# A change to a kernel

A Trainium2 kernel in raw Bass. Each change is traced through the code before it is run; then its result is given, and at the end why.

## The inputs

The reference program's inputs, by name, type and shape:

~~~text
x: float32 [8, 512, 512]
ctx_2048: float32 [8, 77, 1024]
mask_S_fk1: float32 [512]
mask_S_fk0: float32 [512]
L0_xattn_Wq: float32 [512, 1024]
L0_xattn_Wk: float32 [1024, 1024]
L0_xattn_Wv: float32 [1024, 1024]
L0_xattn_Wo: float32 [1024, 512]
L0_xattn_bo: float32 [512]
L0_xattn_token_indices_A: int32 [2]
L0_xattn_token_indices_B: int32 [2]
L1_xattn_wq: float32 [512, 512]
L1_xattn_wk: float32 [1024, 128]
L1_xattn_wv: float32 [1024, 128]
L1_xattn_wo: float32 [512, 512]
L1_xattn_norm_w: float32 [512]
L2_xattn_Wq: float32 [512, 1024]
L2_xattn_Wk: float32 [1024, 1024]
L2_xattn_Wv: float32 [1024, 1024]
L2_xattn_Wo: float32 [1024, 512]
L2_xattn_bo: float32 [512]
L2_xattn_token_indices_A: int32 [2]
L2_xattn_token_indices_B: int32 [2]
L3_xattn_wq: float32 [512, 512]
L3_xattn_wk: float32 [1024, 128]
L3_xattn_wv: float32 [1024, 128]
L3_xattn_wo: float32 [512, 512]
L3_xattn_norm_w: float32 [512]
~~~

## The kernel

This version passes the check below. Parts that the changes do not touch are left out, as marked.

~~~python
from collections import namedtuple
from contextlib import ExitStack
import concourse.bass as bass
from concourse import mybir
F32 = mybir.dt.float32
F32R = mybir.dt.float32r
I32 = mybir.dt.int32
ALU = mybir.AluOpType
ACT = mybir.ActivationFunctionType
AX_X = mybir.AxisListType.X
P = 128
B, TOK, D = 8, 512, 512
CTX, CW = 77, 1024
ROWS = B * CTX
KC = CW // P
XC = D // P
PAIRS = 2
GROUPS, GH = 4, 4
TILES = TOK // P
SC = GH * CTX
PART = 2048
BLK = 256
HALF = ROWS // 2
SUPPRESS, EPS = 20.0, 1e-5
VROWS = [min(P, ROWS - P * r) for r in range(-(-ROWS // P))]
class Kind:
    def __init__(self, name, heads_wide, kv_blocks, pieces, out_chunks):
        self.name = name
        self.Q = heads_wide
        self.blocks = kv_blocks
        self.pieces = pieces
        self.O = out_chunks
        self.DH = 128 * heads_wide // GH
        self.key_dmas = 2 if name == "A" else GH
TWICE = 2
REST_A, REST_B = 32, 64
PAIR = 2 * CTX
def value_pieces(outs):
    blocks, pieces = [], []
    if outs == 2:
        for m in range(2):
            first, rest = len(blocks), len(blocks) + 1
            blocks += [(m, m), (TWICE, m)]
            row = P - (PAIR - REST_A)
            pieces += [(2 * m, 0, CTX, first, 0, (0, 2)), (2 * m + 1, 0, P - CTX, first, CTX, (0, 2))]
            pieces += [(2 * m + 1, P - CTX, CTX, rest, REST_A * slot + row, parts)
                       for slot, parts in enumerate(((0, 1), (1, 2), (0, 1)))]
        return blocks, pieces
    blocks = [(0, 0), (1, 0), (TWICE, 0)]
    for n in range(2):
        for h in range(GH):
            lo, hi = max(h * CTX, n * P), min((h + 1) * CTX, n * P + P)
            if lo < hi:
                pieces.append((h, lo - h * CTX, hi - h * CTX, n, lo - n * P, (0, 2)))
    row, t0 = 2 * P - (SC - REST_B), 2 * P - (GH - 1) * CTX
    pieces += [(GH - 1, t0, CTX, TWICE, row, (0, 2)), (GH - 1, t0, CTX, TWICE, 64 + row, (0, 1))]
    return blocks, pieces
KIND_A = Kind("A", 2, *value_pieces(2), 8)
KIND_B = Kind("B", 1, *value_pieces(1), 4)
RING = 3
UNITS = B * GROUPS
NU = 4 * UNITS
BATCHES = 4 * B
STEPS = NU + 2
SPLIT_AT = ((0, 1), (2, 3), (), ())
SQUARE_AT = ((0, 1), (2,), (3,), ())
QUARTER = PART // 4
WEIGHTS = [("woA0", 0, 2, (0, 0, 1, 1)), ("woA1", 0, 3, (2, 2, 3, 3)),
# ... lines 69 to 72 left out
PIECES = [(name, p, part, c, at[c]) for name, p, part, at in WEIGHTS for c in range(4)]
def kind(u):
    return KIND_B if u // UNITS % 2 else KIND_A
def part_of_queries(layer):
    return (0, 0, 2, 2)[layer]
def part_of_outputs(layer):
    return (2, 1, 0, 3)[layer]
class Plan:
# ... lines 81 to 95 left out
    def late(self, s):
        found = self.projections(s) if s >= 0 else []
        return found[-1:] if s < NU and kind(s).name == "B" else []
    def projections(self, s):
        found = []
        for gb in range(max(0, s // GROUPS - 3), min(BATCHES - 1, s // GROUPS + 1)):
            layer, b = divmod(gb, B)
            for m in range(XC):
                at = GROUPS * gb + 5
                if layer % 2 and b < B - 1:
                    at += m
                elif layer == 1:
                    at += m // 2
                if at == s:
                    found.append((gb, m))
        return found
    def gathered(self, u):
        return u - UNITS * (u // (2 * UNITS)) + 1
    def rest_later(self, u):
        return kind(u).name == "A" and u + 2 < NU and kind(u + 2).name == "A"
    def biased(self, u, t):
        return TILES * (u - UNITS * (u // (2 * UNITS))) + t + 1
    def stats_at(self, s):
        gb = (s + 1) // GROUPS
        return gb if (s + 1) % GROUPS == 0 and gb < BATCHES and gb // B % 2 else None
    def split(self, s):
        gb = s // GROUPS + 1
        return [(gb, k) for k in SPLIT_AT[s % GROUPS]] if 1 <= gb < BATCHES else []
    def squared(self, s):
        gb = s // GROUPS + 1
        return [(gb, k) for k in SQUARE_AT[s % GROUPS]] if 1 <= gb < BATCHES else []
    def pieces(self, s):
        return [n for n, piece in enumerate(PIECES) if piece[4] == s]
    def b_batch(self, gb):
        return gb % B + B * (gb // (2 * B))
    def batch_before(self, gb):
        return gb - 1 if gb % B else gb - B - 1
    def square_count(self, gb, k):
        return XC * self.b_batch(gb) + k + 1
    def sums_before(self, gb, k):
        return (XC - 1) * self.b_batch(gb) + max(k - 1, 0)
    def keys_count(self, u):
        return 16 * sum(kind(v).key_dmas for v in range(u % 2, u + 1, 2))
    def vals_count(self, u):
        return 16 * sum(len(kind(v).pieces) for v in range(u % 2, u + 1, 2))
    def keys_zeroed(self, u):
        return 2 * (u // UNITS) + u % 2 + 1 if u % UNITS < 2 else 0
    def vals_zeroed(self, u):
        return 2 * (u // UNITS) + u % 2 + 1 if u % UNITS < 2 else 0
    def weights_ready(self, what, layer):
        names = {"q": ("wqA1", "wqB"), "o": ("woA1", "woB")}[what]
        found = [n for n, piece in enumerate(PIECES) if piece[1] == layer // 2 and piece[0] == names[layer % 2]]
        return found[-1] + 1 if found else 0
    def scaled_before(self, n):
        return sum(piece[0] == "wqB" for piece in PIECES[:n + 1])
    def part_free(self, n):
        def queried(u):
            return "q", self.q[("q", u, kind(u).Q - 1)] + 1
        def projected(layer):
            return "acc", self.acc[("proj", B * layer + B - 1, XC - 1)] + 1
        i, c = divmod(n, 4)
        if i < 2 or c:
            return None
        return {2: queried(UNITS - 3), 3: queried(UNITS - 1), 4: projected(0), 5: projected(0),
                6: queried(2 * UNITS - 1), 7: projected(1), 8: queried(3 * UNITS - 3), 9: queried(3 * UNITS - 1)}[i]
def three_passes(pe, out, weights, moving, start, stop):
    pe.matmul(out, weights[0], moving[0], start=start, stop=False)
    pe.matmul(out, weights[0], moving[1], start=False, stop=False)
    return pe.matmul(out, weights[1], moving[0], start=False, stop=stop)
class Lasting:
    def __init__(self, nc, ctx):
        def sb(name, shape, dt):
            return ctx.enter_context(nc.sbuf_tensor(name, shape, dt))
        self.w_s = sb("w_s", [P, 4, 2, PART], F32R)
        self.x_s = sb("x_s", [P, 2, 2, XC, TOK], F32R)
        self.ident = sb("ident", [P, P], F32)
        self.mean_w = sb("mean_w", [P, 1], F32)
        self.mhalf = sb("mhalf", [P, TILES], F32)
        self.bias_s = sb("bias_s", [P, PAIRS, TILES, CTX], F32)
        self.bo = sb("bo", [P, PAIRS, XC], F32)
        self.nw = sb("nw", [P, PAIRS, XC], F32)
Context = namedtuple("Context", "sync scalar vector gpsimd tensor late_lo k_lo all_drained k_stored v_stored chain chain_end "
                                "all_keys all_vals wide_keys wide_vals")
def context_part(nc, ctx, lasting, ctxT, kvw, k_scr, v_scr, k1_scr, v1_scr, x_in, wqA, boA, normB, masks, tokens,
                  token_words):
    NJ = PAIRS * GROUPS + 1
    assert NJ == B + 1
    early = ExitStack()
    def sb(name, shape, dt):
        return early.enter_context(nc.sbuf_tensor(name, shape, dt))
    def sem(name):
        return ctx.enter_context(nc.semaphore(name))
# ... lines 188 to 191 left out
    v_out = sb("v_out", [P, len(VROWS), 2, BLK], F32R)
    banks = [early.enter_context(nc.psum_tensor(f"ctx_bank{i}", [P, 512], F32)) for i in range(8)]
# ... lines 194 to 209 left out
    k_stored, v_stored = sem("k_stored"), sem("v_stored")
# ... lines 211 to 213 left out
    NV = len(VROWS)
    FULL = sum(r == P for r in VROWS)
    def late_parts(n):
        if n == 0:
            return [x_s[:, 0, h].rearrange("p k n -> p (k n)") for h in range(2)]
        return [w_A[:, n - 1, h] for h in range(2)]
    def keys_stored(j):
        return 64 * j
    def vals_stored(j):
        return 32 * j
# ... lines 224 to 269 left out
        def split_weights(slot, j):
            if j:
                act.wait_ge(w_loaded[slot], 16 * (j + slot))
                if slot == 0:
                    act.wait_ge(k_mm, 4 * j)
                else:
                    act.wait_ge(v_mm, NV * j)
            else:
                act.wait_ge(w_loaded[slot], 16)
            act.activation(w_s[:, slot, 0], w_raw[:, slot], ACT.Copy).then_inc(w_hi[slot], 1)
        def drain_keys(n, j):
            m, h = n // 2, n % 2
            act.wait_ge(k_mm, 4 * j + n + 1)
            if n == 0 and j:
                act.wait_ge(k_stored, keys_stored(j))
            act.activation(k_out[:, m, 0, h * HALF:(h + 1) * HALF], banks[n][:, 0:HALF], ACT.Copy)\
               .then_inc(k_hi, 1)
        def drain_values(r, j):
            act.wait_ge(v_mm, NV * j + r + 1)
            if r == 0 and j:
                act.wait_ge(v_stored, vals_stored(j))
            act.activation(v_out[0:VROWS[r], r, 0], banks[4 + r % 4][0:VROWS[r], 0:BLK], ACT.Copy)\
               .then_inc(v_hi, 1)
        def split_late(n):
            act.wait_ge(late_loaded[n], 16)
            act.activation(late_parts(n)[0], w_raw[:, n % 2], ACT.Copy).then_inc(late_hi, 1)
# ... lines 296 to 317 left out
        def split_weights(slot, j):
            dve.wait_ge(w_hi[slot], j + slot)
            dve.tensor_tensor(w_s[:, slot, 1], w_raw[:, slot], w_s[:, slot, 0].bitcast(F32), ALU.subtract)\
               .then_inc(w_lo[slot], 1)
        def drain_keys(n, j):
            m, h = n // 2, n % 2
            dve.wait_ge(k_hi, 4 * j + n + 1)
            dve.tensor_tensor(k_out[:, m, 1, h * HALF:(h + 1) * HALF], banks[n][:, 0:HALF],
                              k_out[:, m, 0, h * HALF:(h + 1) * HALF].bitcast(F32), ALU.subtract)\
               .then_inc(k_lo, 1)
        def drain_values(r, j):
            dve.wait_ge(v_hi, NV * j + r + 1)
            dve.tensor_tensor(v_out[0:VROWS[r], r, 1], banks[4 + r % 4][0:VROWS[r], 0:BLK],
                              v_out[0:VROWS[r], r, 0].bitcast(F32), ALU.subtract).then_inc(v_lo, 1)
        def split_late(n):
            hi, lo = late_parts(n)
            dve.wait_ge(late_hi, n + 1)
            dve.tensor_tensor(lo, w_raw[:, n % 2], hi.bitcast(F32), ALU.subtract).then_inc(late_lo, 1)
# ... lines 336 to 345 left out
        def link(ins):
            links[0] += 1
            ins.then_inc(chain, 1)
            dve.wait_ge(chain, links[0])
# ... lines 350 to 384 left out
    def gpsimd(pool):
        pool.wait_ge(ctx_lo, KC)
        pool.memset(ctx_raw[:, 0:3], 0.0).then_inc(cleared, 1)
        pool.memset(ident[:, :], 0.0).then_inc(consts, 1)
        pool.memset(mean_w[:, :], KIND_B.DH / D).then_inc(consts, 1)
        pool.memset(mhalf[:, :], -0.5).then_inc(consts, 1)
        pool.wait_ge(consts, 3)
        pool.wait_ge(cleared, 1)
        pool.affine_select(out=ident[:, :], in_=ident[:, :], compare_op=ALU.not_equal, fill=1.0, base=0,
                           pattern=[[-1, P]], channel_multiplier=1).then_inc(consts, 1)
        pool.iota(iota_t, [[1, CTX]], base=0, channel_multiplier=0,
                  allow_small_or_imprecise_dtypes=True).then_inc(consts, 1)
    def tensor(pe):
        def keys(n, k):
            m, h = n // 2, n % 2
            mm = three_passes(pe, banks[n][:, 0:HALF],
                              [w_s[:, 0, s, BLK * k + m * P:BLK * k + m * P + P] for s in range(2)],
                              [ctx_s[:, s, k, h * HALF:(h + 1) * HALF] for s in range(2)],
                              k == 0, k == KC - 1)
            if k == KC - 1:
                mm.then_inc(k_mm, 1)
        def values(r, j):
            if NV * j + r >= 4:
                pe.wait_ge(v_lo, NV * j + (1 if r == 4 else 0))
            for k in range(KC):
                mm = three_passes(pe, banks[4 + r % 4][0:VROWS[r], 0:BLK],
                                  [ctx_s[:, s, k, r * P:r * P + VROWS[r]] for s in range(2)],
                                  [w_s[:, 1, s, BLK * k:BLK * (k + 1)] for s in range(2)],
                                  k == 0, k == KC - 1)
            mm.then_inc(v_mm, 1)
# ... lines 415 to 434 left out
def whole_block(nc, lasting, context_args, x_in, stream, k_scr, v_scr, k1_scr, v1_scr, wqA, woA, wqB, woB):
    with ExitStack() as ctx:
        def sb(name, shape, dt):
            return ctx.enter_context(nc.sbuf_tensor(name, shape, dt))
        def sem(name):
            return ctx.enter_context(nc.semaphore(name))
        context = context_part(nc, ctx, lasting, *context_args)
# ... lines 442 to 446 left out
        rinv = sb("rinv", [P, 2, 4 * GH], F32)
        ms = sb("ms", [P, 2, TILES], F32)
        rstd = sb("rstd", [P, 2, TILES], F32)
        o_s = sb("o_s", [P, 2, 8, TOK], F32R)
        xsq = sb("xsq", [P, TOK], F32)
        x_power = sb("x_power", [P, TOK], F32)
        rest = sb("rest", [P, TILES, P], F32)
        sb("unused", [P, 384], F32)
        q_s = sb("q_s", [P, 2, 2, 2, TOK], F32R)
        prob = sb("prob", [P, 2, TILES, SC], F32)
        pT_s = sb("pT_s", [P, 6, TOK], F32R)
        x_back = sb("x_back", [P, XC, TOK], F32)
        stage = sb("stage", [P, 2, QUARTER], F32)
        w_s, x_s, ident, mean_w, mhalf = lasting.w_s, lasting.x_s, lasting.ident, lasting.mean_w, lasting.mhalf
        bias_s, bo, nw = lasting.bias_s, lasting.bo, lasting.nw
        def bank(name):
            return ctx.enter_context(nc.psum_tensor(name, [P, 512], F32))
        q_bank = [bank("q_bank0"), bank("q_bank1")]
        s_bank = [bank("s_bank0"), bank("s_bank1")]
        t_bank = [bank("t_bank0"), bank("t_bank1")]
# ... lines 467 to 471 left out
        vals_loaded = [sem("vals_loaded0"), sem("vals_loaded1")]
        x_hi, x_lo, x_sq, x_power_sem = map(sem, ("x_hi", "x_lo", "x_sq", "x_power_sem"))
        q_mm, q_hi, q_out = map(sem, ("q_mm", "q_hi", "q_out"))
        s_mm, s_max, s_sub = map(sem, ("s_mm", "s_max", "s_sub"))
        s_opened, s_biased = sem("s_opened"), sem("s_biased")
        p_exp, p_sum, p_inv, p_norm = map(sem, ("p_exp", "p_sum", "p_inv", "p_norm"))
        p_gathered, rest_zeroed = sem("p_gathered"), sem("rest_zeroed")
        t_mm, t_hi, t_lo = map(sem, ("t_mm", "t_hi", "t_lo"))
        acc_mm, o_hi, acc_out = map(sem, ("acc_mm", "o_hi", "acc_out"))
        rstd_ready, end_mm, end_out = sem("rstd_ready"), sem("end_mm"), sem("end_out")
        w_loaded = [sem("w_loaded0"), sem("w_loaded1")]
        w_scaled, w_hi, w_lo = map(sem, ("w_scaled", "w_hi", "w_lo"))
        keys_zeroed, vals_zeroed = sem("keys_zeroed"), sem("vals_zeroed")
        plan = Plan()
        def after(eng, semaphore, value):
            if value > 0:
                eng.wait_ge(semaphore, value)
        def o_chunk(u, m):
            b = u // GROUPS % B
            return u % GROUPS * 2 + m if kind(u).name == "A" else b % 2 * 4 + u % GROUPS
        ends = [q_bank[0], q_bank[1], s_bank[0], s_bank[1]]
        def front(gb, k):
            return XC * (gb - 1) + k
        block = ctx.enter_context(nc.Block())
        @block.sync
        def _(sp):
            def load_front(gb, k):
                n = front(gb, k)
                if n >= RING:
                    before = divmod(n - RING, XC)
                    sp.wait_ge(x_lo, n - RING + 1)
                    if kind(GROUPS * (before[0] + 1)).name == "B":
                        sp.wait_ge(x_sq, plan.square_count(before[0] + 1, before[1]))
                src = x_in if gb < B else stream
                sp.dma_start(x_front[:, n % RING], src[gb % B][:, k]).then_inc(front_loaded[n % RING], 16)
            def load_back(gb, m):
                if gb:
                    sp.wait_ge(stored[m], 16 * gb)
                src = x_in if gb < B else stream
                sp.dma_start(x_back[:, m], src[gb % B][:, m]).then_inc(back_loaded[m], 16)
            def load_keys(u):
                g, slot, b, p = u % GROUPS, u % 2, u // GROUPS % B, u // (2 * UNITS)
                if u >= 2:
                    sp.wait_ge(s_mm, TILES * (u - 2) + TILES)
                after(sp, keys_zeroed, plan.keys_zeroed(u))
                if kind(u).name == "A":
# ... lines 518 to 527 left out
            def load_vals(u):
                g, slot, b, p, w = u % GROUPS, u % 2, u // GROUPS % B, u // (2 * UNITS), kind(u).DH
                if u >= 2:
                    sp.wait_ge(acc_mm, plan.acc[("pv", u - 2, kind(u - 2).Q - 1)] + 1)
                after(sp, vals_zeroed, plan.vals_zeroed(u))
                vals = vals_s[:, slot].bitcast(F32)
                for h, t0, t1, blk, row, (first, last) in kind(u).pieces:
                    src = (v_scr[4 * p + g, b, t0:t1, first:last, w * h:w * h + w] if kind(u).name == "A"
                           else v1_scr[p, b, t0:t1, first:last, w * g:w * g + w])
                    col = w * h % P
                    sp.dma_start(vals[row:row + t1 - t0, blk, 0:last - first, col:col + w], src)\
                      .then_inc(vals_loaded[slot], 16)
            def load_weights(n):
                if n >= 2:
                    sp.wait_ge(w_lo, n - 1)
                name, p, _, c, _ = PIECES[n]
                src = {"wqA1": lambda: wqA[p, 1], "wqA0": lambda: wqA[p, 0], "woA0": lambda: woA[p, 0],
                       "woA1": lambda: woA[p, 1], "wqB": lambda: wqB[p], "woB": lambda: woB[p]}[name]()
                sp.dma_start(stage[:, n % 2], src[:, QUARTER * c:QUARTER * (c + 1)]).then_inc(w_loaded[n % 2], 16)
            def store(gb, m):
                sp.wait_ge(acc_out, plan.acc[("proj", gb, m)] + 1)
                sp.dma_start(stream[gb % B][:, m], x_back[:, m]).then_inc(stored[m], 16)
            def begin(part):
                if part == 0:
                    sp.wait_ge(context.k_stored, context.wide_keys)
                    sp.wait_ge(context.v_stored, context.wide_vals)
                    sp.wait_ge(keys_zeroed, 2)
                    load_keys(0)
# ... lines 556 to 558 left out
                elif part < 3:
                    sp.wait_ge(vals_zeroed, 2)
                    load_vals(part - 1)
                else:
# ... lines 563 to 567 left out
            for s in range(STEPS):
                if s == 0:
                    sp.wait_ge(context.k_stored, context.all_keys)
                    sp.wait_ge(context.v_stored, context.all_vals)
                for n in plan.pieces(s - 1):
                    if n + 2 < len(PIECES):
# ... lines 574 to 596 left out
        def _(pe):
            def scores(u, t):
                slot, out, tok = u % 2, s_bank[t % 2], slice(t * P, t * P + P)
                if kind(u).name == "A":
                    pe.wait_ge(s_biased, plan.biased(u, t))
                    keys = keys_s[:, slot].rearrange("q (c h n) -> q c h n", c=2, h=2)
                    for c in range(2):
                        if t == 0:
                            pe.wait_ge(q_out, plan.q[("q", u, c)] + 1)
                            if c == 0:
                                pe.wait_ge(keys_loaded[slot], plan.keys_count(u))
                        cols = out[:, 2 * CTX * c:2 * CTX * (c + 1)]
                        pe.matmul(cols, q_s[:, slot, 0, c, tok], keys[:, c, 0], start=False, stop=False,
                                  skip_group_check=True)
                        yield
                        pe.matmul(cols, q_s[:, slot, 0, c, tok], keys[:, c, 1], start=False, stop=False,
                                  skip_group_check=True)
                        yield
                        mm = pe.matmul(cols, q_s[:, slot, 1, c, tok], keys[:, c, 0], start=False, stop=c == 1,
                                       skip_group_check=True)
                        if c == 1:
                            mm.then_inc(s_mm, 1)
                        yield
                else:
                    pe.wait_ge(s_sub, TILES * u + t - 1)
                    if t == 0:
                        pe.wait_ge(q_out, plan.q[("q", u, 0)] + 1)
                        pe.wait_ge(keys_loaded[slot], plan.keys_count(u))
                    keys = keys_s[:, slot].rearrange("q (h n) -> q h n", h=2)
                    three_passes(pe, out[:, 0:SC], [q_s[:, slot, h, 0, tok] for h in range(2)],
                                 [keys[:, h] for h in range(2)], True, True).then_inc(s_mm, 1)
                    yield
# ... lines 629 to 655 left out
            def turn(u, n):
# ... lines 657 to 660 left out
                if n == TWICE and a:
                    pe.wait_ge(p_gathered, plan.gathered(u))
                for t in range(TILES):
                    base = PAIR * n if a else P * n
                    if n < TWICE:
                        rows, p = P, prob[:, u % 2, t, base:base + P]
                    else:
                        rows, p = (P, rest[:, t]) if a else (64, prob[:, u % 2, t, SC - REST_B:SC])
                    mm = pe.transpose(t_bank[(3 * u + n) % 2][0:rows, t * P:t * P + P], p, ident[:, :])
                mm.then_inc(t_mm, 1)
            def values(u):
                pe.wait_ge(vals_loaded[u % 2], plan.vals_count(u))
                if u == 0:
                    pe.wait_ge(rest_zeroed, 1)
                for m in range(kind(u).Q):
                    item = plan.acc[("pv", u, m)]
                    after(pe, acc_out, item - 1)
                    out = acc_bank[item % 2][:, :]
                    mine = [i for i, (_, o) in enumerate(kind(u).blocks) if o == m]
                    for i in mine:
                        n = kind(u).blocks[i][0]
                        pe.wait_ge(t_lo, 3 * u + n + 1)
                        v = [vals_s[:, u % 2, i, h] for h in range(2)]
                        terms = [(v[0], 2 * n), (v[0], 2 * n + 1), (v[1], 2 * n)]
                        if n == TWICE:
                            terms = [(v[0], 2 * n + m)] if kind(u).name == "A" else [(v[0], 2 * n), (v[1], 2 * n)]
                        for w, part in terms:
                            mm = pe.matmul(out, w, pT_s[:, part], start=i == mine[0] and part == 2 * n and w is v[0],
                                           stop=i == mine[-1] and w is terms[-1][0] and part == terms[-1][1])
                            if i == mine[-1] and w is terms[-1][0] and part == terms[-1][1]:
                                mm.then_inc(acc_mm, 1)
                            yield
            def project(gb, m):
# ... lines 694 to 699 left out
                Q = kind(u).Q
                for k in range(kind(u).O):
                    if m == 0 and k >= kind(u).O - Q:
                        pe.wait_ge(acc_out, plan.acc[("pv", last, k - (kind(u).O - Q))] + 1)
                    w = [w_s[:, base + k // 4, h, 512 * (k % 4) + m * P:512 * (k % 4) + m * P + P] for h in range(2)]
                    mm = three_passes(pe, acc_bank[item % 2][:, :], w,
# ... lines 706 to 708 left out
            def finish(ks):
                u = NU - GROUPS
                base = part_of_outputs(3)
                for k in ks:
                    pe.wait_ge(acc_out, plan.acc[("pv", u + k, 0)] + 1)
                    for m in range(XC):
                        if k == 0:
                            if m < 2:
                                pe.wait_ge(q_out, len(plan.q))
                            else:
                                pe.wait_ge(s_sub, TILES * NU)
                        w = [w_s[:, base, h, 512 * k + m * P:512 * k + m * P + P] for h in range(2)]
                        mm = three_passes(pe, ends[m][:, :], w, [o_s[:, h, o_chunk(u + k, 0)] for h in range(2)],
# ... lines 722 to 724 left out
            def stats(gb):
                item = plan.q[("stats", gb)]
                out = q_bank[item % 2]
                after(pe, q_out, item - 1)
                pe.wait_ge(x_power_sem, plan.sums_before(gb, XC))
                for t in range(TILES):
                    mm = pe.matmul(out[:, t:t + 1], x_power[:, t * P:t * P + P], mean_w[:, :],
                                   start=t == 0, stop=t == TILES - 1, skip_group_check=True)
                mm.then_inc(q_mm, 1)
            def run(work, n):
                for _ in range(n):
                    next(work, None)
            def beside(small, large, n):
                for i in range(6):
                    next(small, None)
                    run(large, n * (i + 1) // 6 - n * i // 6)
            context.tensor(pe)
            pe.wait_ge(context.k_lo, context.all_drained)
            pe.wait_ge(context.late_lo, 3)
            for i in range(2):
                mm = pe.matmul(s_bank[i][:, 0:SC], x_s[:, 0, 0, 0, 0:P], x_s[:, 0, 0, 0, 0:SC], start=True, stop=True)
                mm.then_inc(s_opened, 1)
            run(queries(0), 24)
            for s in range(STEPS):
                q = queries(s + 1) if s + 1 < NU else iter(())
                v = values(s - 2) if 0 <= s - 2 < NU else iter(())
                a = s < NU and kind(s).name == "A"
                def turned(n):
                    if 0 <= s - 1 < NU:
                        turn(s - 1, n)
                if a:
                    half = 12 if kind(s + 1).name == "A" else 6
                    beside(scores(s, 0), q, half)
                    beside(scores(s, 1), q, half)
                    beside(scores(s, 2), v, 4)
                    turned(0)
                    beside(scores(s, 3), v, 4)
                    turned(1)
                    turned(2)
                    for gb, m in plan.projections(s):
                        project(gb, m)
                    if plan.stats_at(s) is not None:
                        stats(plan.stats_at(s))
# ... lines 768 to 797 left out
        def _(act):
            def split_x(gb, k):
                n = front(gb, k)
                act.wait_ge(front_loaded[n % RING], 16 * (n // RING + 1))
                if gb >= 2:
                    act.wait_ge(q_mm, plan.q[("q", GROUPS * gb - 5, kind(GROUPS * gb - 5).Q - 1)] + 1)
                act.activation(x_s[:, gb % 2, 0, k], x_front[:, n % RING], ACT.Copy).then_inc(x_hi, 1)
            def square_x(gb, k):
                n = front(gb, k)
                act.wait_ge(front_loaded[n % RING], 16 * (n // RING + 1))
                if k == 0:
                    if plan.b_batch(gb) >= 1:
                        act.wait_ge(q_mm, plan.q[("stats", plan.batch_before(gb))] + 1)
                    act.activation(x_power[:, :], x_front[:, n % RING], ACT.Square).then_inc(x_sq, 1)
                else:
                    after(act, x_power_sem, plan.sums_before(gb, k))
                    act.activation(xsq[:, :], x_front[:, n % RING], ACT.Square).then_inc(x_sq, 1)
            def bias(u, t):
                if u >= NU or kind(u).name == "B":
                    return
                if u == 0 and t < 2:
                    act.wait_ge(s_opened, t + 1)
                after(act, s_sub, TILES * u + t - 1)
                act.activation(s_bank[t % 2][:, 0:SC].rearrange("q (h n) -> q h n", h=GH),
                               bias_s[:, u // (2 * UNITS), t].unsqueeze(1).broadcast_to([P, GH, CTX]), ACT.Copy)\
                    .then_inc(s_biased, 1)
            def exps(u, half):
                if kind(u).name == "A":
                    act.wait_ge(s_sub, TILES * u + 2 * half + 2)
                    act.activation(prob[:, u % 2, 2 * half:2 * half + 2], prob[:, u % 2, 2 * half:2 * half + 2],
                                   ACT.Exp, scale=float(KIND_A.DH) ** -0.5).then_inc(p_exp, 1)
                    return
                gb = u // GROUPS
                if half == 0:
                    act.wait_ge(rstd_ready, plan.b_batch(gb) + 1)
                for t in range(2 * half, 2 * half + 2):
                    act.wait_ge(s_sub, TILES * u + t + 1)
                    e = act.activation(prob[:, u % 2, t], prob[:, u % 2, t], ACT.Exp, scale=rstd[:, gb % 2, t:t + 1])
                e.then_inc(p_exp, 1)
            def split_q(u):
                for m in range(kind(u).Q):
                    item = plan.q[("q", u, m)]
                    act.wait_ge(q_mm, item + 1)
                    if m == 0 and u >= 2:
                        act.wait_ge(s_mm, TILES * (u - 2) + TILES)
                    act.activation(q_s[:, u % 2, 0, m], q_bank[item % 2][:, :], ACT.Copy).then_inc(q_hi, 1)
                    yield
            def split_t(u, n):
                if u == 0 and n == 0:
                    act.wait_ge(context.v_stored, context.all_vals)
                act.wait_ge(t_mm, 3 * u + n + 1)
                if n == TWICE and kind(u).name == "A":
                    for m in range(2):
                        e = act.activation(pT_s[0:64, 2 * n + m], t_bank[(3 * u + n) % 2][64 * m:64 * m + 64, :],
                                           ACT.Copy)
                    e.then_inc(t_hi, 1)
                    return
                rows = 64 if n == TWICE else P
                act.activation(pT_s[0:rows, 2 * n], t_bank[(3 * u + n) % 2][0:rows, :], ACT.Copy).then_inc(t_hi, 1)
            def split_o(u, m):
                item = plan.acc[("pv", u, m)]
                act.wait_ge(acc_mm, item + 1)
                act.activation(o_s[:, 0, o_chunk(u, m)], acc_bank[item % 2][:, :], ACT.Copy).then_inc(o_hi, 1)
            def split_weights(n):
                name, _, part, c, _ = PIECES[n]
                free = plan.part_free(n)
                act.wait_ge(w_loaded[n % 2], 16 * (n // 2 + 1))
                if name == "wqB":
                    act.wait_ge(w_scaled, plan.scaled_before(n))
                if free:
                    act.wait_ge({"q": q_mm, "acc": acc_mm}[free[0]], free[1])
                act.activation(w_s[:, part, 0, QUARTER * c:QUARTER * (c + 1)], stage[:, n % 2], ACT.Copy).then_inc(w_hi, 1)
            context.scalar(act)
            bias(0, 0)
# ... lines 872 to 874 left out
            for s in range(STEPS):
                q = split_q(s + 1) if s + 1 < NU else iter(())
                pv = kind(s - 2).Q if 0 <= s - 2 < NU else 0
                def turned(n):
                    if 0 <= s - 1 < NU:
                        split_t(s - 1, n)
                def fresh_x():
                    for gb, k in plan.split(s):
                        split_x(gb, k)
                    for gb, k in plan.squared(s):
                        if kind(GROUPS * gb).name == "B":
                            square_x(gb, k)
                def weights():
                    for n in plan.pieces(s):
                        split_weights(n)
                if s < NU and kind(s).name == "A":
# ... lines 891 to 898 left out
                    bias(s + 1, 0)
                    weights()
                    if pv:
                        split_o(s - 2, pv - 1)
                    turned(1)
                    bias(s + 1, 1)
                    exps(s, 1)
                    turned(2)
                    fresh_x()
                else:
                    if s < NU:
                        exps(s, 0)
                        exps(s, 1)
                    bias(s + 1, 0)
# ... lines 913 to 923 left out
        def _(dve):
            def tile_scores(u, t):
                slot = u % 2
                scored = s_bank[t % 2][:, 0:SC].rearrange("q (h n) -> q h n", h=GH)
                top = mx[:, slot, GH * t:GH * t + GH]
                dve.wait_ge(s_mm, TILES * u + t + 1)
                dve.tensor_reduce(top, scored, AX_X, ALU.max).then_inc(s_max, 1)
                if t == 0 and u >= 2:
                    dve.wait_ge(t_mm, 3 * (u - 2) + 3)
                dve.wait_ge(s_max, TILES * u + t + 1)
                dve.tensor_tensor(prob[:, slot, t].rearrange("q (h n) -> q h n", h=GH), scored,
                                  top.unsqueeze(2).broadcast_to([P, GH, CTX]), ALU.subtract).then_inc(s_sub, 1)
            def rest_q(u):
                for m in range(kind(u).Q):
                    item = plan.q[("q", u, m)]
                    dve.wait_ge(q_hi, plan.q_splits[("q", u, m)] + 1)
                    dve.tensor_tensor(q_s[:, u % 2, 1, m], q_bank[item % 2][:, :], q_s[:, u % 2, 0, m].bitcast(F32),
                                      ALU.subtract).then_inc(q_out, 1)
                    yield
            def rest_t(u, n):
                dve.wait_ge(t_hi, 3 * u + n + 1)
                if n == TWICE and kind(u).name == "A":
                    for m in range(2):
                        e = dve.tensor_tensor(pT_s[64:64 + REST_A, 2 * n + m],
                                              t_bank[(3 * u + n) % 2][64 * m:64 * m + REST_A, :],
                                              pT_s[0:REST_A, 2 * n + m].bitcast(F32), ALU.subtract)
                    e.then_inc(t_lo, 1)
                elif n == TWICE:
                    dve.tensor_tensor(pT_s[64:P, 2 * n], t_bank[(3 * u + n) % 2][0:64, :],
                                      pT_s[0:64, 2 * n].bitcast(F32), ALU.subtract).then_inc(t_lo, 1)
                else:
                    dve.tensor_tensor(pT_s[:, 2 * n + 1], t_bank[(3 * u + n) % 2][:, :], pT_s[:, 2 * n].bitcast(F32),
                                      ALU.subtract).then_inc(t_lo, 1)
            def rest_o(u, m):
                item, c = plan.acc[("pv", u, m)], o_chunk(u, m)
                dve.wait_ge(o_hi, plan.o_splits[("pv", u, m)] + 1)
                dve.tensor_tensor(o_s[:, 1, c], acc_bank[item % 2][:, :], o_s[:, 0, c].bitcast(F32), ALU.subtract)\
                   .then_inc(acc_out, 1)
            def denominators(u):
                slot = u % 2
                dve.wait_ge(p_exp, 2 * u + 2)
                dve.tensor_reduce(sums[:, slot], prob[:, slot].rearrange("q t (h n) -> q (t h) n", h=GH),
                                  AX_X, ALU.add).then_inc(p_sum, 1)
                dve.wait_ge(p_sum, u + 1)
                dve.reciprocal(rinv[:, slot], sums[:, slot]).then_inc(p_inv, 1)
            def mean_squares(gb):
                item = plan.q[("stats", gb)]
                dve.wait_ge(q_mm, item + 1)
                dve.tensor_scalar(ms[:, gb % 2], q_bank[item % 2][:, 0:TILES], EPS * KIND_B.DH, None, ALU.add)\
                   .then_inc(q_out, 1)
            def add_result(gb, m):
                item, p = plan.acc[("proj", gb, m)], gb // (2 * B)
                dve.wait_ge(acc_mm, item + 1)
                dve.wait_ge(back_loaded[m], 16 * (gb + 1))
                out, here = acc_bank[item % 2][:, :], x_back[:, m]
                if kind(GROUPS * gb).name == "A":
                    dve.scalar_tensor_tensor(out=here, in0=out, scalar=bo[:, p, m:m + 1], in1=here,
                                             op0=ALU.add, op1=ALU.add).then_inc(acc_out, 1)
                else:
                    dve.tensor_tensor(here, out, here, ALU.add).then_inc(acc_out, 1)
            context.vector(dve)
            for _ in rest_q(0):
                pass
            dve.wait_ge(context.k_stored, context.all_keys)
            for s in range(STEPS):
                q = rest_q(s + 1) if s + 1 < NU else iter(())
                pv = kind(s - 2).Q if 0 <= s - 2 < NU else 0
                def turned(n):
                    if 0 <= s - 1 < NU:
                        rest_t(s - 1, n)
                if s < NU and kind(s).name == "A":
                    tile_scores(s, 0)
                    if s >= 2 and plan.rest_later(s - 2):
                        rest_t(s - 2, TWICE)
                    for gb, m in plan.late(s - 1):
                        add_result(gb, m)
                    next(q, None)
                    tile_scores(s, 1)
                    next(q, None)
                    tile_scores(s, 2)
                    if pv == 2:
                        rest_o(s - 2, 0)
                    turned(0)
                    tile_scores(s, 3)
                    turned(1)
                    if pv:
                        rest_o(s - 2, pv - 1)
                    denominators(s)
                    if s >= 1 and not plan.rest_later(s - 1):
                        rest_t(s - 1, TWICE)
                    for gb, m in plan.projections(s):
                        add_result(gb, m)
                    if plan.stats_at(s) is not None:
                        mean_squares(plan.stats_at(s))
                else:
                    if s < NU:
# ... lines 1020 to 1037 left out
            for m in range(XC):
                dve.wait_ge(end_mm, m + 1)
                dve.wait_ge(back_loaded[m], 16 * BATCHES)
                dve.tensor_tensor(x_back[:, m], ends[m][:, :], x_back[:, m], ALU.add).then_inc(end_out, 1)
        @block.gpsimd
        def _(pool):
            def rest_x(gb, k):
                n = front(gb, k)
                pool.wait_ge(x_hi, n + 1)
                pool.tensor_tensor(x_s[:, gb % 2, 1, k], x_front[:, n % RING], x_s[:, gb % 2, 0, k].bitcast(F32),
                                   ALU.subtract).then_inc(x_lo, 1)
            def add_square(gb, k):
                pool.wait_ge(x_sq, plan.square_count(gb, k))
                after(pool, x_power_sem, plan.sums_before(gb, k))
                pool.tensor_tensor(x_power[:, :], x_power[:, :], xsq[:, :], ALU.add).then_inc(x_power_sem, 1)
            def scale_weights(n):
                _, p, _, c, _ = PIECES[n]
                pool.wait_ge(w_loaded[n % 2], 16 * (n // 2 + 1))
                pool.tensor_scalar(stage[:, n % 2], stage[:, n % 2], nw[:, p, c:c + 1], None, ALU.mult)\
                    .then_inc(w_scaled, 1)
            def rest_weights(n):
                _, _, part, c, _ = PIECES[n]
                here = slice(QUARTER * c, QUARTER * (c + 1))
                pool.wait_ge(w_hi, n + 1)
                pool.tensor_tensor(w_s[:, part, 1, here], stage[:, n % 2], w_s[:, part, 0, here].bitcast(F32),
                                   ALU.subtract).then_inc(w_lo, 1)
            def normalise(u):
                slot = u % 2
                pool.wait_ge(p_inv, u + 1)
                view = prob[:, slot].rearrange("q t (h n) -> q (t h) n", h=GH)
                pool.tensor_tensor(view, view, rinv[:, slot].unsqueeze(2).broadcast_to([P, TILES * GH, CTX]),
                                   ALU.mult).then_inc(p_norm, 1)
                if kind(u).name == "A":
                    pool.wait_ge(p_norm, u + 1)
                    if u % UNITS:
                        pool.wait_ge(t_mm, 3 * u)
                    twice = rest[:, :, :].rearrange("q t (w d n) -> q t w d n", w=2, d=2)
                    ends = prob[:, slot].rearrange("q t (w n) -> q t w n", w=2)[:, :, :, PAIR - REST_A:PAIR]
                    for copy in range(2):
                        ins = pool.tensor_copy(twice[:, :, :, copy], ends)
                    ins.then_inc(p_gathered, 1)
            def root(gb):
                pool.wait_ge(q_out, plan.q[("stats", gb)] + 1)
                pool.tensor_tensor(rstd[:, gb % 2], ms[:, gb % 2], mhalf[:, :], ALU.pow).then_inc(rstd_ready, 1)
            context.gpsimd(pool)
            pool.wait_ge(context.chain, context.chain_end)
            for slot in range(2):
                pool.memset(keys_s[:, slot].bitcast(F32), 0.0).then_inc(keys_zeroed, 1)
            for slot in range(2):
                pool.memset(vals_s[:, slot].bitcast(F32), 0.0).then_inc(vals_zeroed, 1)
            pool.wait_ge(vals_zeroed, 2)
            pool.wait_ge(context.v_stored, context.all_vals)
            pool.memset(pT_s[64 + REST_A:P, 2 * TWICE:2 * TWICE + 2].bitcast(F32), 0.0).then_inc(rest_zeroed, 1)
            pool.wait_ge(rest_zeroed, 1)
            for s in range(STEPS):
                def weights():
                    for n in plan.pieces(s):
                        rest_weights(n)
                a = s < NU and kind(s).name == "A"
                for n in plan.pieces(s):
                    if PIECES[n][0] == "wqB":
                        scale_weights(n)
                if s < NU:
                    if s + 2 < NU and kind(s + 2) is not kind(s):
                        pool.wait_ge(s_mm, TILES * s + TILES)
                        pool.memset(keys_s[:, s % 2].bitcast(F32), 0.0).then_inc(keys_zeroed, 1)
                    if s >= 2 and kind(s) is not kind(s - 2):
                        pool.wait_ge(acc_mm, plan.acc[("pv", s - 2, kind(s - 2).Q - 1)] + 1)
                        pool.memset(vals_s[:, s % 2].bitcast(F32), 0.0).then_inc(vals_zeroed, 1)
                    if a:
                        weights()
# ... lines 1109 to 1118 left out
def build(nc, words):
    def dram(name, shape, dt=F32, kind="ExternalInput"):
        return nc.dram_tensor(name, shape, dt, kind=kind).ap()
# ... lines 1122 to 1130 left out
    v_scr = dram("v_scr", (PAIRS * GROUPS, ROWS, 2, BLK), kind="Internal")
    k1_scr = dram("k1_scr", (PAIRS, B, P, 2, CTX), kind="Internal")
    v1_scr = dram("v1_scr", (PAIRS, ROWS, 2, P), kind="Internal")
# ... lines 1134 to 1143 left out
def kernel(**inputs):
# ... lines 1145 to 1147 left out
    def arr(name):
        return np.asarray(inputs[name])
    def by_channel(w, chunks):
        return w.reshape(chunks, P, -1).transpose(1, 0, 2)
    def blocks(w):
        return by_channel(w, KC).reshape(P, KC, -1, BLK).transpose(2, 0, 1, 3)
# ... lines 1154 to 1160 left out
    two = lambda name, pair: np.stack([arr(f"{l}_xattn_{name}") for l in pair])
    A, BB = ("L0", "L2"), ("L1", "L3")
# ... lines 1163 to 1186 left out
~~~

## The check

Each version is built for the chip and then run in the instruction-level simulator with its race detector on. The run must end, and the outputs must be finite and agree with the reference within bounds. A version can fail by a data race, a semaphore race, a deadlock, NaN or inf, wrong values, a read of memory that it has not written, or a refusal by the build. The simulator fills memory that was never written with NaN and refuses most reads of bytes that still belong to an earlier tile.

## Change 1, to the kernel above

~~~diff
--- before.py
+++ after.py
@@ -41,19 +41,18 @@
         for m in range(2):
             first, rest = len(blocks), len(blocks) + 1
             blocks += [(m, m), (TWICE, m)]
-            row = P - (PAIR - REST_A)
-            pieces += [(2 * m, 0, CTX, first, 0, (0, 2)), (2 * m + 1, 0, P - CTX, first, CTX, (0, 2))]
-            pieces += [(2 * m + 1, P - CTX, CTX, rest, REST_A * slot + row, parts)
-                       for slot, parts in enumerate(((0, 1), (1, 2), (0, 1)))]
+            row = REST_A * m + P - (PAIR - REST_A)
+            pieces += [(2 * m, 0, CTX, first, 0, 2), (2 * m + 1, 0, P - CTX, first, CTX, 2),
+                       (2 * m + 1, P - CTX, CTX, rest, row, 2), (2 * m + 1, P - CTX, CTX, rest, 64 + row, 1)]
         return blocks, pieces
     blocks = [(0, 0), (1, 0), (TWICE, 0)]
     for n in range(2):
         for h in range(GH):
             lo, hi = max(h * CTX, n * P), min((h + 1) * CTX, n * P + P)
             if lo < hi:
-                pieces.append((h, lo - h * CTX, hi - h * CTX, n, lo - n * P, (0, 2)))
+                pieces.append((h, lo - h * CTX, hi - h * CTX, n, lo - n * P, 2))
     row, t0 = 2 * P - (SC - REST_B), 2 * P - (GH - 1) * CTX
-    pieces += [(GH - 1, t0, CTX, TWICE, row, (0, 2)), (GH - 1, t0, CTX, TWICE, 64 + row, (0, 1))]
+    pieces += [(GH - 1, t0, CTX, TWICE, row, 2), (GH - 1, t0, CTX, TWICE, 64 + row, 1)]
     return blocks, pieces
 KIND_A = Kind("A", 2, *value_pieces(2), 8)
 KIND_B = Kind("B", 1, *value_pieces(1), 4)
@@ -111,8 +110,6 @@
         return found
     def gathered(self, u):
         return u - UNITS * (u // (2 * UNITS)) + 1
-    def rest_later(self, u):
-        return kind(u).name == "A" and u + 2 < NU and kind(u + 2).name == "A"
     def biased(self, u, t):
         return TILES * (u - UNITS * (u // (2 * UNITS))) + t + 1
     def stats_at(self, s):
@@ -450,11 +447,11 @@
         o_s = sb("o_s", [P, 2, 8, TOK], F32R)
         xsq = sb("xsq", [P, TOK], F32)
         x_power = sb("x_power", [P, TOK], F32)
-        rest = sb("rest", [P, TILES, P], F32)
+        rest = sb("rest", [P, TILES, 2 * REST_A], F32)
         sb("unused", [P, 384], F32)
         q_s = sb("q_s", [P, 2, 2, 2, TOK], F32R)
         prob = sb("prob", [P, 2, TILES, SC], F32)
-        pT_s = sb("pT_s", [P, 6, TOK], F32R)
+        pT_s = sb("pT_s", [P, 5, TOK], F32R)
         x_back = sb("x_back", [P, XC, TOK], F32)
         stage = sb("stage", [P, 2, QUARTER], F32)
         w_s, x_s, ident, mean_w, mhalf = lasting.w_s, lasting.x_s, lasting.ident, lasting.mean_w, lasting.mhalf
@@ -475,7 +472,7 @@
         s_mm, s_max, s_sub = map(sem, ("s_mm", "s_max", "s_sub"))
         s_opened, s_biased = sem("s_opened"), sem("s_biased")
         p_exp, p_sum, p_inv, p_norm = map(sem, ("p_exp", "p_sum", "p_inv", "p_norm"))
-        p_gathered, rest_zeroed = sem("p_gathered"), sem("rest_zeroed")
+        p_gathered = sem("p_gathered")
         t_mm, t_hi, t_lo = map(sem, ("t_mm", "t_hi", "t_lo"))
         acc_mm, o_hi, acc_out = map(sem, ("acc_mm", "o_hi", "acc_out"))
         rstd_ready, end_mm, end_out = sem("rstd_ready"), sem("end_mm"), sem("end_out")
@@ -531,11 +528,11 @@
                     sp.wait_ge(acc_mm, plan.acc[("pv", u - 2, kind(u - 2).Q - 1)] + 1)
                 after(sp, vals_zeroed, plan.vals_zeroed(u))
                 vals = vals_s[:, slot].bitcast(F32)
-                for h, t0, t1, blk, row, (first, last) in kind(u).pieces:
-                    src = (v_scr[4 * p + g, b, t0:t1, first:last, w * h:w * h + w] if kind(u).name == "A"
-                           else v1_scr[p, b, t0:t1, first:last, w * g:w * g + w])
+                for h, t0, t1, blk, row, parts in kind(u).pieces:
+                    src = (v_scr[4 * p + g, b, t0:t1, 0:parts, w * h:w * h + w] if kind(u).name == "A"
+                           else v1_scr[p, b, t0:t1, 0:parts, w * g:w * g + w])
                     col = w * h % P
-                    sp.dma_start(vals[row:row + t1 - t0, blk, 0:last - first, col:col + w], src)\
+                    sp.dma_start(vals[row:row + t1 - t0, blk, 0:parts, col:col + w], src)\
                       .then_inc(vals_loaded[slot], 16)
             def load_weights(n):
                 if n >= 2:
@@ -665,13 +662,11 @@
                     if n < TWICE:
                         rows, p = P, prob[:, u % 2, t, base:base + P]
                     else:
-                        rows, p = (P, rest[:, t]) if a else (64, prob[:, u % 2, t, SC - REST_B:SC])
+                        rows, p = 64, rest[:, t] if a else prob[:, u % 2, t, SC - REST_B:SC]
                     mm = pe.transpose(t_bank[(3 * u + n) % 2][0:rows, t * P:t * P + P], p, ident[:, :])
                 mm.then_inc(t_mm, 1)
             def values(u):
                 pe.wait_ge(vals_loaded[u % 2], plan.vals_count(u))
-                if u == 0:
-                    pe.wait_ge(rest_zeroed, 1)
                 for m in range(kind(u).Q):
                     item = plan.acc[("pv", u, m)]
                     after(pe, acc_out, item - 1)
@@ -681,9 +676,8 @@
                         n = kind(u).blocks[i][0]
                         pe.wait_ge(t_lo, 3 * u + n + 1)
                         v = [vals_s[:, u % 2, i, h] for h in range(2)]
-                        terms = [(v[0], 2 * n), (v[0], 2 * n + 1), (v[1], 2 * n)]
-                        if n == TWICE:
-                            terms = [(v[0], 2 * n + m)] if kind(u).name == "A" else [(v[0], 2 * n), (v[1], 2 * n)]
+                        terms = [(v[0], 2 * n), (v[1], 2 * n)] if n == TWICE else \
+                            [(v[0], 2 * n), (v[0], 2 * n + 1), (v[1], 2 * n)]
                         for w, part in terms:
                             mm = pe.matmul(out, w, pT_s[:, part], start=i == mine[0] and part == 2 * n and w is v[0],
                                            stop=i == mine[-1] and w is terms[-1][0] and part == terms[-1][1])
@@ -756,9 +750,9 @@
                     half = 12 if kind(s + 1).name == "A" else 6
                     beside(scores(s, 0), q, half)
                     beside(scores(s, 1), q, half)
-                    beside(scores(s, 2), v, 4)
+                    beside(scores(s, 2), v, 5)
                     turned(0)
-                    beside(scores(s, 3), v, 4)
+                    beside(scores(s, 3), v, 5)
                     turned(1)
                     turned(2)
                     for gb, m in plan.projections(s):
@@ -846,12 +840,6 @@
                 if u == 0 and n == 0:
                     act.wait_ge(context.v_stored, context.all_vals)
                 act.wait_ge(t_mm, 3 * u + n + 1)
-                if n == TWICE and kind(u).name == "A":
-                    for m in range(2):
-                        e = act.activation(pT_s[0:64, 2 * n + m], t_bank[(3 * u + n) % 2][64 * m:64 * m + 64, :],
-                                           ACT.Copy)
-                    e.then_inc(t_hi, 1)
-                    return
                 rows = 64 if n == TWICE else P
                 act.activation(pT_s[0:rows, 2 * n], t_bank[(3 * u + n) % 2][0:rows, :], ACT.Copy).then_inc(t_hi, 1)
             def split_o(u, m):
@@ -902,8 +890,8 @@
                         split_o(s - 2, pv - 1)
                     turned(1)
                     bias(s + 1, 1)
+                    turned(2)
                     exps(s, 1)
-                    turned(2)
                     fresh_x()
                 else:
                     if s < NU:
@@ -942,13 +930,7 @@
                     yield
             def rest_t(u, n):
                 dve.wait_ge(t_hi, 3 * u + n + 1)
-                if n == TWICE and kind(u).name == "A":
-                    for m in range(2):
-                        e = dve.tensor_tensor(pT_s[64:64 + REST_A, 2 * n + m],
-                                              t_bank[(3 * u + n) % 2][64 * m:64 * m + REST_A, :],
-                                              pT_s[0:REST_A, 2 * n + m].bitcast(F32), ALU.subtract)
-                    e.then_inc(t_lo, 1)
-                elif n == TWICE:
+                if n == TWICE:
                     dve.tensor_tensor(pT_s[64:P, 2 * n], t_bank[(3 * u + n) % 2][0:64, :],
                                       pT_s[0:64, 2 * n].bitcast(F32), ALU.subtract).then_inc(t_lo, 1)
                 else:
@@ -993,8 +975,6 @@
                         rest_t(s - 1, n)
                 if s < NU and kind(s).name == "A":
                     tile_scores(s, 0)
-                    if s >= 2 and plan.rest_later(s - 2):
-                        rest_t(s - 2, TWICE)
                     for gb, m in plan.late(s - 1):
                         add_result(gb, m)
                     next(q, None)
@@ -1008,9 +988,8 @@
                     turned(1)
                     if pv:
                         rest_o(s - 2, pv - 1)
+                    turned(2)
                     denominators(s)
-                    if s >= 1 and not plan.rest_later(s - 1):
-                        rest_t(s - 1, TWICE)
                     for gb, m in plan.projections(s):
                         add_result(gb, m)
                     if plan.stats_at(s) is not None:
@@ -1071,11 +1050,9 @@
                     pool.wait_ge(p_norm, u + 1)
                     if u % UNITS:
                         pool.wait_ge(t_mm, 3 * u)
-                    twice = rest[:, :, :].rearrange("q t (w d n) -> q t w d n", w=2, d=2)
                     ends = prob[:, slot].rearrange("q t (w n) -> q t w n", w=2)[:, :, :, PAIR - REST_A:PAIR]
-                    for copy in range(2):
-                        ins = pool.tensor_copy(twice[:, :, :, copy], ends)
-                    ins.then_inc(p_gathered, 1)
+                    pool.tensor_copy(rest[:, :, :].rearrange("q t (w n) -> q t w n", w=2), ends)\
+                        .then_inc(p_gathered, 1)
             def root(gb):
                 pool.wait_ge(q_out, plan.q[("stats", gb)] + 1)
                 pool.tensor_tensor(rstd[:, gb % 2], ms[:, gb % 2], mhalf[:, :], ALU.pow).then_inc(rstd_ready, 1)
@@ -1085,10 +1062,6 @@
                 pool.memset(keys_s[:, slot].bitcast(F32), 0.0).then_inc(keys_zeroed, 1)
             for slot in range(2):
                 pool.memset(vals_s[:, slot].bitcast(F32), 0.0).then_inc(vals_zeroed, 1)
-            pool.wait_ge(vals_zeroed, 2)
-            pool.wait_ge(context.v_stored, context.all_vals)
-            pool.memset(pT_s[64 + REST_A:P, 2 * TWICE:2 * TWICE + 2].bitcast(F32), 0.0).then_inc(rest_zeroed, 1)
-            pool.wait_ge(rest_zeroed, 1)
             for s in range(STEPS):
                 def weights():
                     for n in plan.pieces(s):
~~~

### Trace

1. The diff, in order.
- `value_pieces`: kind A's rest block gets rows `REST_A*m + 6` and 64 above them. Tuples end in a count (1 or 2) instead of a range. Touches `vals_s` and `vals_loaded`.
- `rest_later` removed from `Plan`.
- `rest` goes from [P,4,128] to [P,4,64] and `pT_s` from 6 to 5 parts, so later SBUF addresses move.
- `rest_zeroed` semaphore removed.
- `load_vals`: slices `0:parts`.
- `turn`: n=2 transposes 64 columns for A as for B.
- `values`: `rest_zeroed` wait removed; n=2 uses two terms on part 4.
- PE step: `v` runs 5+5 instead of 4+4.
- ACT: `split_t` loses its A branch; `turned(2)` moves before `exps(s, 1)`.
- DVE: `rest_t` loses its A branch; the deferred rest is replaced by `turned(2)` before `denominators(s)`.
- Pool: one gather copy instead of two; start-up waits and the `pT_s` memset removed.

2. Pieces for A. `row = 32*m + 128 - (154-32)` gives 6 (m=0) and 38 (m=1). The tail of head 2m+1 is tokens 51..77, 26 rows: 6..32 and 70..96 for m=0, 38..64 and 102..128 for m=1. All lie within 128 and are disjoint. The source `v_scr[..., 0:parts, ...]` has 26 rows, 2 or 1 parts and 64 columns, matching `vals[row:row+26, blk, 0:parts, 64:128]`. `col = w*h % P` is 64 for odd h. Head 2m occupies columns 0..64 of the first block only, so the shapes agree.

3. Arithmetic. `rest[:, t]` holds w=0 in columns 0..32 and w=1 in 32..64, each the last 32 of 154 columns. After transposition, row 32w+i is pair column 122+i. Token 51 of the odd head is column 128, so i=6 and the row is 32m+6, as placed. ACT writes high parts to rows 0..64 of part 4; DVE writes low parts to rows 64..128. Term `(v[0], 4)` gives Vhi·Phi + Vhi·Plo, and `(v[1], 4)` gives Vlo·Phi. Does the other pair leak in, or does v[1] meet rows 64..128? For A those positions of `vals_s` stay zero: the pool's memset precedes the loads through `vals_zeroed`, and every A unit writes the same positions. At a kind switch, `vals_s[:, s % 2]` is zeroed again. The sum is right.

4. Unwritten bytes. The removed memset covered `pT_s[96:128, 4:6]`. Part 5 no longer exists, and rows 96..128 of part 4 are now written by `pT_s[64:P, 2 * n]` before `t_lo`, for which `values` waits. No NaN arises here. The removed PE wait on `rest_zeroed` has no setter left, and no other line names it.

5. Flags. For m=0, `start` is true only for i=`mine[0]`, part 0, v[0]; for m=1, only for part 2, v[0]. For the rest block i is not `mine[0]`. `stop` and the increment fall on `(v[1], 4)` once. One `acc_mm` increment per m remains.

6. Yields. A has 3+2 per m, so 10. `beside(..., v, 5)` twice runs 10 in steps where s is A: `5*(i+1)//6 - 5*i//6` sums to 5. For s=64, 65, v is a B unit with 3+3+2=8, and `next(work, None)` absorbs the excess. For s=32, 33 an A unit's 10 yields run in the left-out B branch of the PE loop; that count cannot be read here.

7. Overwriting `pT_s`. `split_t(s-1, 0)` writes part 0, and the DVE then writes part 1, after `t_mm` from `turn(s-1, 0)`. Before that transpose the PE issued 5 items of `values(s-2)`, which is all of m=0 and so every reader of parts 0 and 1. Parts 2, 3 and 4 are read by m=1, finished before `turned(1)` and `turned(2)`. The Trainium skill's TensorE page says matmuls complete in program order, and a transpose is a matmul, so `t_mm` covers those reads. With a B unit as v, its first 3 items read parts 0 and 1, also inside 5. Closed.

8. New order and deadlock. In A step s, ACT `turned(2)` waits `t_mm >= 3(s-1)+3`, set by the PE after `scores(s, 3)`. The PE needs `p_gathered` for s-1, whose chain is `exps(s-1, 1)`, `denominators(s-1)`, `normalise(s-1)`. None needs `exps(s, 1)` or `denominators(s)`. DVE `turned(2)` waits `t_hi` from ACT `turned(2)`, now ahead of `exps(s, 1)`; then `denominators(s)` waits `p_exp >= 2s+2`. Were ACT still to run `exps` first there would be no cycle either. Tile 3's `s_sub` precedes both. The lines opening `turn` are left out and unchanged. `t_lo` still rises in the order 3u+1, 3u+2, 3u+3, with one increment per call. Closed.

9. Gather. `rest` viewed as (w n), w=2, is [P,4,2,32], matching `ends`. Pool reads SBUF `prob` after its `p_norm` wait and writes after `t_mm >= 3u`, which covers `turn(u-1, 2)`. One increment per A unit still fits `gathered(u)`: at u=64 it is 33. The transpose [128,64] into `t_bank[0:64, ...]` is legal, as is the DVE subtraction with one PSUM input and both inputs at partition 0.

10. Addresses. Buffers of the closed `early` stack are reused, so a shift matters. The declarations for both stacks are partly left out; sizes inferred from use: `ctx_raw` 19712, `ctx_s` 39424, `w_raw` 16384, `k_out` 9856, `v_out` 10240. In that order `ctx_s` ends at 59136, `w_raw` at 75520, `k_out` at 85376, `v_out` at 95616. In the later stack, `x_front` 6144, `keys_s` 4928, `vals_s` 8192 and the small ones 448 give 19712. Then `o_s` 32768, `xsq` and `x_power` 2048 each, `rest` now 1024 and `unused` 1536 reach 59136.

11. So `q_s` now covers 59136..75520, `prob` 75520..85376 and `pT_s` 85376..95616, exactly over `w_raw`, `k_out` and `v_out`. Their guards match: DVE `rest_q(0)` writes `q_s` after products that follow the PE's `late_lo` wait; `prob` follows `k_stored >= all_keys`; `pT_s` follows ACT's `v_stored >= all_vals`. `x_back` begins at 95616, where `v_out` ends. The sizes are inferred, yet the coincidences are exact.

12. Removed pool waits. `vals_zeroed >= 2` and `v_stored` served the removed memset. Pool's first write to `prob` follows `p_inv`, which follows the DVE's `k_stored` wait. SP waits `vals_zeroed` itself. Nothing is left unordered.

13. Forecast. No fault was found. The riskiest new access is ACT's single write of `pT_s[0:64, 4]` over data of the previous unit, closed by `act.wait_ge(t_mm, 3 * u + n + 1)` with all ten products ahead of that transpose. Left over is the unseen B branch draining ten items at s=32 and 33. The version should pass.

Verdict before the run: it passes the check (chance of passing: 93 in 100).

### Result

The version passed the check. It also gave the right result on a Trainium2 chip.

## Why change 1 passed

A near version failed with a data race:

~~~text
RaceCondition: Single-core race (core 0)
WRITE(x_back) without proper synchronization with prior op READ(v_out) that updates v_stored to 192, but this WRITE only waited on v_stored >= 160. Both are SDMA packets (numbered per (queue, engine) ring, over the whole run, in the order their producers registered them): prior is packets on HWDGE queue of SP (qSPDynamicHW) engines 0,1,2,3,4,5,6,7,8,9,10,11,12 (#82 on engine 0); current is packets on HWDGE queue of SP (qSPDynamicHW) engines 0,1,2,3,4,5,6,7,8,9,10,11,12,13,14,15 (#88 on engine 0): the two DMAs spray these bytes over their engines differently (or the simulator does not know whic [cut]
[cut]
~~~

From that version to this one:

~~~diff
--- before.py
+++ after.py
@@ -449,5 +449,5 @@
         x_power = sb("x_power", [P, TOK], F32)
         rest = sb("rest", [P, TILES, 2 * REST_A], F32)
-        sb("unused", [P, 128], F32)
+        sb("unused", [P, 384], F32)
         q_s = sb("q_s", [P, 2, 2, 2, TOK], F32R)
         prob = sb("prob", [P, 2, TILES, SC], F32)
~~~

The easiest place to break is the SBUF layout behind the smaller `rest`. The early stack's buffers share bytes with the later ones. By sizes inferred from use (some declarations are left out), `v_out` ends at byte 95616 counted from the start of the early stack. With `rest` at 1024 bytes, `sb("unused", [P, 384], F32)` adds 1536. Then `q_s`, `prob` and the 10240-byte `pT_s` end at 95616, so `x_back` starts just past `v_out`.

The near version pads with 128 floats, 512 bytes. Everything after sits 1024 bytes lower, and `x_back` covers the last 1024 bytes of `v_out`: the low part of r=4. That block has 104 rows, which fits the message's 13 engines (0 to 12). Its store raises `v_stored` to 192, while the `x_back` load had waited only for 160. `load_back(0, m)` has no wait of its own, so the read and the write are unordered.

The deciding rule is from the message: a DMA overwriting bytes that an earlier DMA reads, where the two spray those bytes over different engines, is not ordered after it by sharing the queue; a wait on that DMA's full count orders it. The Trainium skill's DMA page says that nothing orders DMAs across the 16 engines, so sharing the SP queue does not order these two. `pT_s` may lie on `v_out` because ACT first runs `act.wait_ge(context.v_stored, context.all_vals)`.

The trace in hindsight. The forecast was right. Step 11 decided it: "`x_back` begins at 95616, where `v_out` ends". The recount gives the same totals in steps 10 and 11: 19712, 59136, 75520, 85376, 95616. The near run settles the doubt over inferred sizes in favour of that boundary. Steps 10 and 11 rest on declarations partly left out. Step 6 left the B branch at s=32 and 33 open, and the same case stands at s=96 and 97; the pass settles both. Step 13 ranks the write of `pT_s[0:64, 4]` as riskiest, but the near run shows that the padding before `q_s` was the tighter place.

To carry over. When a buffer shrinks in a stack whose bytes overlay an earlier phase's buffers, add up the later offsets again and check each DMA destination that moves down against the earlier phase's last stores and the count its issuer has waited for.
